# A change to a kernel

A Trainium2 kernel in raw Bass. Each change is traced through the code before it is run; then its result is given, and at the end why.

## The inputs

From the reference program:

~~~python
kernel_name = 'mk_perceiver_d2_seqx_r8_4fb63a'
~~~

The reference program's inputs, by name, type and shape:

~~~text
x: float32 [4, 128, 128]
ctx_1024: float32 [4, 2048, 128]
mask_BxS2_bk1: bool [4, 2048]
L0_xattn_Wq: float32 [128, 128]
L0_xattn_bq: float32 [128]
L0_xattn_Wk: float32 [128, 128]
L0_xattn_bk: float32 [128]
L0_xattn_Wv: float32 [128, 128]
L0_xattn_bv: float32 [128]
L0_xattn_Wo: float32 [128, 128]
L0_xattn_bo: float32 [128]
L0_attn_ln_w: float32 [128]
L0_attn_ln_b: float32 [128]
L0_attn_qkv_w: float32 [384, 128]
L0_attn_qkv_b: float32 [384]
L0_attn_out_w: float32 [128, 128]
L0_attn_out_b: float32 [128]
L0_ffn_wqkv: float32 [2, 128, 1536]
L0_ffn_q_scale: float32 [2, 64]
L0_ffn_k_scale: float32 [2, 64]
L0_ffn_wo: float32 [2, 512, 128]
L0_ffn_ln_g: float32 [2, 128]
L0_ffn_ln_b: float32 [2, 128]
L0_ffn_w1: float32 [2, 128, 682]
L0_ffn_b1: float32 [2, 682]
L0_ffn_w2: float32 [2, 341, 128]
L0_ffn_b2: float32 [2, 128]
L1_xattn_Wq: float32 [128, 128]
L1_xattn_bq: float32 [128]
L1_xattn_Wk: float32 [128, 128]
L1_xattn_bk: float32 [128]
L1_xattn_Wv: float32 [128, 128]
L1_xattn_bv: float32 [128]
L1_xattn_Wo: float32 [128, 128]
L1_xattn_bo: float32 [128]
L1_attn_W_spin: float32 [128, 128]
L1_attn_b_spin: float32 [128]
L1_attn_W_global: float32 [128, 128]
L1_attn_W_J: float32 [128, 128]
L1_attn_beta: float32 [1]
L1_ffn_gate_w: float32 [128, 8]
L1_ffn_sh_gate: float32 [128, 256]
L1_ffn_sh_up: float32 [128, 256]
L1_ffn_sh_down: float32 [256, 128]
L1_ffn_rt_gate: float32 [8, 128, 256]
L1_ffn_rt_up: float32 [8, 128, 256]
L1_ffn_rt_down: float32 [8, 256, 128]
~~~

## The kernel

This version passes the check below. Parts that the changes do not touch are left out, as marked.

~~~python
import concourse.bass as bass
from concourse import mybir
from contextlib import ExitStack
F32 = mybir.dt.float32
BF16 = mybir.dt.bfloat16
U8 = mybir.dt.uint8
ALU = mybir.AluOpType
ACT = mybir.ActivationFunctionType
AX = mybir.AxisListType
P = 128
B = 4
D = 128
H = 16
HD = D // H
CTX = 2048
TILES = CTX // P
PAIRS = H // 2
QUADS = H // 4
BANK = 512
CHUNKS = CTX // BANK
VW = HD + 1
STACK = 6 * HD
PART_K = (0, 0, 0, 1, 1, 2)
PART_Q = (0, 1, 2, 0, 1, 0)
MASK_ROW = 2 * STACK
KROWS_MAX = MASK_ROW + 1
KROWS_EXP = MASK_ROW + 4
MASKED = -1.0e25
SLOTS = QUADS * TILES
AHEAD = 24
MAX_PLAN = [0, 0, 0] + [2 if t in (4, 8, 12) else 1 for t in range(3, SLOTS)]
KEYS_MID_AT = (2, 4, 5, 7)
MAX_ROWS_AT = 12
FH = 8
FD = 64
INNER = FH * FD
HID = 341
HT = (128, 128, 85)
E = 8
EI = 256
def spread(ap, axis, n):
    shape = list(ap.shape)
    assert shape[axis] == 1
    shape[axis] = n
    return ap.broadcast_to(shape)
def perceiver(nc, a, out):
    ctx = ExitStack()
    with ctx:
        def sb(name, shape, dt=F32):
            return ctx.enter_context(nc.sbuf_tensor(name, shape, dt))
        sems, loads = {}, {}
        def sem(name):
            if name not in sems:
                sems[name] = ctx.enter_context(nc.semaphore(name))
            return sems[name]
        NORMS = ("xattn0", "a0", "a1", "f0", "g0", "g1", "xattn1", "s1", "m1")
        APART = {"norm_ready": ("f0",), "normT_psum": ("a0", "f0"), "normT_ready": ("a0", "f0")}
        def nth(signal, tag):
            return [t for t in NORMS if t not in APART.get(signal, ())].index(tag) + 1
# ... lines 60 to 64 left out
        k_part = [sb(f"k_part{i}", [P, CTX], BF16) for i in range(3)]
# ... lines 66 to 112 left out
        mask_bias = sb("mask_bias", [P, B * CTX // P], BF16)
# ... lines 114 to 127 left out
        HALF = PAIRS * CTX // 2
# ... lines 129 to 140 left out
        ps = ctx.enter_context(nc.psum_tensor("ps", [P, 8, BANK], F32))
        E0, OB, XB = 4, 6, 7
        k_dram = nc.dram_tensor("k_dram", (3, P, CTX), BF16, kind="Internal").ap()
        m_dram = nc.dram_tensor("m_dram", (B, CTX), BF16, kind="Internal").ap()
        q_dram = nc.dram_tensor("q_dram", (3, P, B * P), BF16, kind="Internal").ap()
        block = ctx.enter_context(nc.Block())
        def flat(ap):
            return ap.rearrange("p b q -> p (b q)")
# ... lines 149 to 211 left out
        MU = 2 * E + 2
# ... lines 213 to 243 left out
            def weigh(u):
                b, half = u // 2, u % 2
                pe.wait_ge(sem("a_exp_ready"), u + 1)
                if half == 0:
                    pe.wait_ge(sem("a_v_ready"), b + 2)
                    if b:
                        pe.wait_ge(sem("a_sums_ready"), b)
                for i in range(8):
                    h = 8 * half + i
                    last = pe.matmul(ps[32 * (h % 4):32 * (h % 4) + VW, OB, h // 4 * P:(h // 4 + 1) * P],
                                     a_v[:, b, h, :], a_probs[u % 2][:, i, :], start=True, stop=True)
                last.then_inc(sem("a_probs_used"), 1)
# ... lines 256 to 311 left out
            def weigh(b):
                pe.wait_ge(sem("f_probsTa_ready"), n + b + 1)
                pe.wait_ge(sem("f_probsTb_ready"), n + b + 1)
                if b:
                    pe.wait_ge(sem("f_oT_ready"), n + b)
                for h in range(FH):
                    last = pe.matmul(ps[FD * (h % 2):FD * (h % 2) + FD, OB, h // 2 * P:(h // 2 + 1) * P],
                                     f_v[b][:, h * FD:(h + 1) * FD], f_probsT[:, h, :], start=True, stop=True)
                last.then_inc(sem("f_o_psum"), 1)
# ... lines 321 to 432 left out
            def rows_from(bank):
                return ps[:, bank, :].rearrange("p (b q) -> p b q", b=B)
# ... lines 435 to 510 left out
            def rows_from(bank):
                return ps[:, bank, :].rearrange("p (b q) -> p b q", b=B)
# ... lines 513 to 539 left out
        def wide(v, n):
            return spread(v.rearrange("p (a b) -> p a b", b=1), 2, n)
# ... lines 542 to 753 left out
        def pool_middle1(pool, rstd_of):
            rstd_of("s1")
            rstd_of("m1")
        FREED_BY = {"T": "ctxT_ready", "K": "k_rest_ready", "V": "v_ready", "M": "max_taken"}
        @block.sync
        def _(sp):
            def load(dst, src, name):
                sp.dma_start(dst, src).then_inc(sem(name), 16)
                loads[name] = loads.get(name, 0) + 16
            def col(ap):
                return ap.rearrange("(p a) -> p a", a=1)
            def rows(ap):
                return spread(ap.rearrange("(a n) -> a n", a=1), 0, P)
            def load_context(b):
                src = a["ctx"][bass.ds(b, 1), :, :].rearrange("o (t p) d -> p (o t) d", p=P)
                for half in (slice(0, P // 2), slice(P // 2, P)):
                    sp.dma_start(ctx_in[half, :, :], src[half]).then_inc(sem("ctx_in_ready"), 16)
            def store_queries(l):
                if l:
                    sp.wait_ge(sem("qstack_ready"), 192)
                for i in range(3):
                    sp.wait_ge(sem(f"q_part{i}_ready"), l + 1)
                    sp.dma_start(q_dram[i], q_part[i][:, :]).then_inc(sem("q_stored"), 16)
            def stack_queries(l, par):
                if par == 0:
                    sp.wait_ge(sem("q_stored"), 48 * (l + 1))
                    sp.wait_ge(sem("qstack_cleared"), 2)
                for r in range(6):
                    lo = (2 * r + par) * HD
                    src = q_dram[PART_Q[r]].rearrange("(j e d) n -> e d j n", e=2, d=HD)[par]
                    sp.dma_start(qstack[lo:lo + HD, :, par, :, :].rearrange("d j b q -> d j (b q)"), src)\
                      .then_inc(sem("qstack_ready"), 16)
            def stack_rows(i, parity, lo, hi):
                for r in range(6):
                    if PART_K[r] == i:
                        dst = kstack[2 * HD * r:2 * HD * (r + 1), bass.ds(parity, 1), lo:hi, :]
                        src = k_dram[i][lo * 2 * HD:hi * 2 * HD].rearrange("(j p) n -> p j n", p=2 * HD)
                        sp.dma_start(dst.rearrange("p o j n -> p (o j) n"), src)\
                          .then_inc(sem("first_k_stacked" if hi == 2 else "kstack_ready"), 16)
            def stack_keys(n, parity):
                sp.wait_ge(sem("kstack_ready"), n * 96)
                for i in range(3):
                    per = (2, 4, 1)[i]
                    sp.wait_ge(sem(f"k_part{i}_ready"), n * per + per)
                    sp.dma_start(k_dram[i], k_part[i][:, :]).then_inc(sem("k_stored"), 16)
                    sp.wait_ge(sem("k_stored"), n * 48 + 16 * (i + 1))
                    stack_rows(i, parity, 0, PAIRS)
            def store_first_keys(i, group):
                sp.wait_ge(sem(f"k_part{i}_ready"), (2, 4, 1)[i])
                rows = (slice(0, 4 * HD), slice(4 * HD, P))[group]
                sp.dma_start(k_dram[i][rows], k_part[i][rows, :]).then_inc(sem(("first_k_stored", "k_stored")[group]), 16)
            def stack_first_keys(group):
                sp.wait_ge(sem(("first_k_stored", "k_stored")[group]), 48)
                for i in range(3):
                    stack_rows(i, 0, *((0, 2), (2, PAIRS))[group])
            def stack_mask(b, parity):
                src = spread(m_dram[bass.ds(b, 1), :].rearrange("o (a n) -> o a n", a=1), 1, PAIRS)
                dst = kstack[MASK_ROW:MASK_ROW + 1, bass.ds(parity, 1), :, :].rearrange("d o j n -> d (o j) n")
                sp.dma_start(dst, src).then_inc(sem("mask_stacked"), 16)
            def rows_under(parities):
                times = len(parities) * PAIRS * CTX // BANK
                src = spread(row_init[MASK_ROW:KROWS_EXP, :].rearrange("d (a n) -> d a n", a=1), 1, times)
                dst = kstack[MASK_ROW:KROWS_EXP, parities[0]:, :, :].rearrange("d o j (c n) -> d (o j c) n", n=BANK)
                sp.dma_start(dst, src).then_inc(sem("rows_stacked"), 16)
            def cross_weights(l):
                for n in ("k", "q", "v", "o"):
                    src = a[f"L{l}_xattn_b{n}"]
                    load(wx[l][n][:, :], a[f"L{l}_xattn_W{n}"], f"w_{n}{l}")
                    load(bx[l][n][:, :], col(src) if n in "qk" else rows(src), f"w_{n}{l}")
            def weights_after():
                cross_weights(1)
                load(wqkv0[:, :], a["L0_attn_qkv_wT"], "w_a0")
                load(bqkv0[:, :], rows(a["L0_attn_qkv_b"]), "w_a0")
                load(wout0[:, :], a["L0_attn_out_wT"], "w_a0")
                load(bout0[:, :], rows(a["L0_attn_out_b"]), "w_a0")
                load(lnw0[:, :], col(a["L0_attn_ln_w"]), "w_a0")
                load(lnb0[:, :], col(a["L0_attn_ln_b"]), "w_a0")
                load(headmask[:, :], a["c_headmask"], "w_a0")
                load(rot[:, :, :], a["c_rot"], "w_rot")
                for l in range(2):
                    for i, n in enumerate(("q", "k")):
                        s = a[f"L0_ffn_{n}_scale"][l]
                        load(rot_scale[:, l, 2 * i, :], rows(s), "w_rot")
                        load(rot_scale[:, l, 2 * i + 1, 0:32], rows(s[32:64]), "w_rot")
                        load(rot_scale[:, l, 2 * i + 1, 32:64], rows(s[0:32]), "w_rot")
                load(band[:, :], a["c_band"], "w_rot")
                load(shift[:, :], a["c_shift"], "w_f0")
                for l in range(2):
                    load(wqkvf[:, l, :], a["L0_ffn_wqkv"][l], "w_f0")
                    load(wof[:, l, :, :], a["L0_ffn_wo"][l].rearrange("(t p) n -> p t n", p=P), "w_f0")
                    load(w1f[:, l, :], a["L0_ffn_w1"][l], "w_f0")
                    load(w2f[:, l, 0:2, :], a["L0_ffn_w2"][l, 0:2 * P, :].rearrange("(t p) n -> p t n", p=P), "w_f0")
                    load(w2f[0:HT[2], l, 2, :], a["L0_ffn_w2"][l, 2 * P:HID, :], "w_f0")
                    load(lgf[:, l:l + 1], col(a["L0_ffn_ln_g"][l]), "w_f0")
                    load(lbf[:, l:l + 1], col(a["L0_ffn_ln_b"][l]), "w_f0")
                    load(b2f[:, l, :], rows(a["L0_ffn_b2"][l]), "w_f0")
                    for ag in range(2):
                        for m in range(3):
                            lo = ag * HID + m * P
                            load(b1f[0:HT[m], l, ag, m:m + 1], col(a["L0_ffn_b1"][l, lo:lo + HT[m]]), "w_f0")
                load(wspin[:, :], a["L1_attn_W_spinT"], "w_a1")
                load(bspin_col[:, :], col(a["L1_attn_b_spin"]), "w_a1")
                load(bspin_row[:, :], rows(a["L1_attn_b_spin"]), "w_a1")
                load(wglob[:, :], a["L1_attn_W_globalT"], "w_a1")
                load(wj[:, :], a["L1_attn_W_JT"], "w_a1")
                load(beta[:, :], rows(a["L1_attn_beta"]), "w_a1")
                load(wgate[:, :], a["L1_ffn_gate_w"], "w_m1")
                load(erank[:, :, :], spread(a["c_erank"].rearrange("(a b) e -> a b e", a=1), 0, P), "w_m1")
# ... lines 862 to 865 left out
            load(mask_u8[:, :], a["mask"].rearrange("(p f) -> p f", p=P), "mask_loaded")
            sp.wait_ge(sem("row_init_ready"), 2)
            rows_under((0, 1))
            for l in range(2):
                n0 = B * l
                if l:
                    sp.wait_ge(sem("q_part2_ready"), 2)
                    rows_under((1,))
                store_queries(l)
                if l == 0:
                    store_first_keys(0, 0)
                stack_queries(l, 0)
                if l == 0:
                    store_first_keys(1, 0)
                    store_first_keys(2, 0)
                stack_queries(l, 1)
                if l:
                    sp.wait_ge(sem("rows_stacked"), 32)
                if l == 0:
                    stack_first_keys(0)
                    for i in range(3):
                        store_first_keys(i, 1)
                    stack_first_keys(1)
                with sp.Fori(0, B - 1) as b:
                    sp.wait_ge(sem("ctxT_psum"), b * 2 + (2 * n0 + 2))
                    load_context(b + 1)
                    nxt_parity = sp.snap((b + 1) % 2)
                    if l:
                        sp.wait_ge(sem("k_part0_ready"), b * 2 + (2 * n0 + 4))
                        stack_mask(b + 1, nxt_parity)
                    stack_keys(b + (n0 + 1), nxt_parity)
                if l == 0:
                    sp.wait_ge(sem("ctxT_psum"), 2 * B)
                    load_context(0)
                    sp.wait_ge(sem("mask_bias_ready"), 1)
                    sp.dma_start(m_dram.rearrange("b (p f) -> (b p) f", p=P // B), mask_bias[:, :])\
                      .then_inc(sem("mask_stored"), 16)
                    weights_after()
                    sp.wait_ge(sem("k_part0_ready"), 2 * B + 2)
                    sp.wait_ge(sem("mask_stored"), 16)
                    stack_mask(0, 0)
                    stack_keys(B, 0)
            sp.wait_ge(sem("v_psum"), 4 * B)
            load(gate_up[:, 0, :, :], a["L1_ffn_rt_gate"].rearrange("e k n -> k e n"), "w_e")
            load(gate_up[:, 1, :, :], a["L1_ffn_rt_up"].rearrange("e k n -> k e n"), "w_e")
# ... lines 911 to 918 left out
        def _(pe):
            def transposes(src, bank, ready, count, name):
                pe.wait_ge(sem(ready), count)
                for b in range(B):
                    last = pe.transpose(ps[:, bank, b * P:(b + 1) * P], src[:, b, :], ident[:, :])
                last.then_inc(sem(name), 1)
# ... lines 925 to 928 left out
            def transpose_context(n, prev):
                for u in range(2):
                    bank = free_pair(prev)
                    if u == 0:
                        pe.wait_ge(sem("ctx_in_ready"), n * 32 + 32)
                    for t in range(8):
                        last = pe.transpose(ps[:, bank + t // 4, (t % 4) * P:(t % 4 + 1) * P],
                                            ctx_in[:, 8 * u + t, :], ident[:, :])
                    last.then_inc(sem("ctxT_psum"), 1)
                    prev.append([("T", n * 2 + (u + 1))])
            def project_keys(l, n, prev):
                for u in range(2):
                    bank = free_pair(prev)
                    pe.wait_ge(sem("ctxT_ready"), n * 2 + (u + 1))
                    for c in range(2):
                        lo = (2 * u + c) * BANK
                        last = pe.matmul(ps[:, bank + c, :], wx[l]["k"][:, :], ctxT[:, lo:lo + BANK],
                                         start=True, stop=True)
                    last.then_inc(sem("k_psum"), 1)
                    prev.append([("K", n * 2 + (u + 1))])
            def project_values(l, n, prev, halves=(0, 1)):
                for u in halves:
                    bank = free_pair(prev)
                    for t in range(8):
                        tile = 8 * u + t
                        last = pe.matmul(ps[:, bank + t // 4, (t % 4) * P:(t % 4 + 1) * P],
                                         ctxT[:, tile * P:(tile + 1) * P], wx[l]["v"][:, :], start=True, stop=True)
                    last.then_inc(sem("v_psum"), 1)
                    prev.append([("V", n * 2 + (u + 1))])
            def max_chunk(n, b, parity, j, c, prev, first=False):
                i, k = c // 4, c % 4
                if c % 2 == 0:
                    free_pair(prev)
                bank = 2 * (len(prev) % 2) + c % 2
                if j == 0 and c == 0 and not first:
                    pe.wait_ge(sem("kstack_ready"), n * 96 + 96)
                pair, half = 2 * j + i // 2, i % 2
                last = pe.matmul(ps[:, bank, :], qstack[0:KROWS_MAX, pair, half, b, :],
                                 kstack[0:KROWS_MAX, parity, pair, k * BANK:(k + 1) * BANK], start=True, stop=True)
                if c % 2:
                    last.then_inc(sem("max_psum"), 1)
                    prev.append([("M", n * 32 + (8 * j + c // 2 + 1))])
            def max_rows(n, j, first=False):
                pe.wait_ge(sem("neg_split_ready"), n * 4 + (j + 1))
                if first:
                    pe.wait_ge(sem("consts_ready"), 1)
                for i in range(4):
                    last = pe.matmul(ps[MASK_ROW:KROWS_EXP, XB, i * P:(i + 1) * P], neg_split[:, i, :], ident_bf[:, :],
                                     start=True, stop=True)
                last.then_inc(sem("max_rows_psum"), 1)
            def weigh(n, s):
                j, t = s // TILES, s % TILES
                pe.wait_ge(sem("exp_ready"), n * 64 + (s + 1))
                if t == 0 and j >= 1:
                    pe.wait_ge(sem("sums_ready"), n * 4 + j)
                for i in range(4):
                    last = pe.matmul(ps[32 * i:32 * i + VW, OB, 0:P], vones[:, t, 4 * j + i, :],
                                     probs[:, s % 4, i, :], start=(t == 0), stop=(t == TILES - 1))
                last.then_inc(sem("probs_used"), 1)
            def transpose_sums(n, j):
                pe.wait_ge(sem("sums_ready"), n * 4 + (j + 1))
                pe.transpose(ps[:, XB, 0:P], sums[:, :], ident[:, :]).then_inc(sem("sumsT_psum"), 1)
            def second_pass(l, n, b, parity, nxt, prev):
                g = AHEAD
                for s in range(SLOTS):
                    j, t = s // TILES, s % TILES
                    if t == 0:
                        pe.wait_ge(sem("max_rows_ready"), n * 4 + (j + 1))
                    if s >= 2:
                        pe.wait_ge(sem("exp_ready"), n * 64 + (s - 1))
                    for p in range(2):
                        pair = 2 * j + p
                        last = pe.matmul(ps[:, E0 + s % 2, p * 2 * P:(p + 1) * 2 * P],
                                         kstack[0:KROWS_EXP, parity, pair, t * P:(t + 1) * P],
                                         qstack[0:KROWS_EXP, pair, :, b, :], start=True, stop=True)
                    last.then_inc(sem("scores_psum"), 1)
                    for _ in range(MAX_PLAN[s]):
                        if g < SLOTS:
                            max_chunk(n, b, parity, g // 16, g % 16, prev)
                        elif nxt is not None and g < SLOTS + AHEAD:
                            if l and g == SLOTS:
                                pe.wait_ge(sem("mask_stacked"), b * 16 + 32)
                            max_chunk(*nxt, g // 16 - QUADS, g % 16, prev)
                        g += 1
                    if s == 1:
                        pe.wait_ge(sem("v_ready"), n * 2 + 2)
                    if s >= 1:
                        weigh(n, s - 1)
                    if t == 3 and j >= 1:
                        transpose_sums(n, j - 1)
                    if t == MAX_ROWS_AT:
                        if j < QUADS - 1:
                            max_rows(n, j + 1)
                        elif nxt is not None:
                            max_rows(nxt[0], 0)
            def end_pass(l, n, nxt, prev):
                if nxt is not None:
                    project_values(l, nxt[0], prev, (0,))
                weigh(n, SLOTS - 1)
                if nxt is not None:
                    project_values(l, nxt[0], prev, (1,))
                else:
                    pe.wait_ge(sem("attended"), n * 4 + (QUADS - 1))
                transpose_sums(n, QUADS - 1)
            def project_out(l):
                transposes(attn_tok, XB, "attended", 16 * (l + 1), "attnT_psum")
                pe.wait_ge(sem(f"w_o{l}"), loads[f"w_o{l}"])
                pe.wait_ge(sem("attnT_ready"), l + 1)
                for b in range(B):
                    last = pe.matmul(ps[:, OB, b * P:(b + 1) * P], xnT[:, b, :], wx[l]["o"][:, :], start=True, stop=True)
                last.then_inc(sem("xo_psum"), 1)
            def cross_attention(l):
                n0 = B * l
                prev = [[], []]
                if l == 0:
                    transpose_context(n0, prev)
                if l:
                    pe.wait_ge(sem("w_v1"), loads["w_v1"])
                    project_values(l, n0, prev)
                transposes(xn, XB, "norm_ready", nth("norm_ready", f"xattn{l}"), "normT_psum")
                pe.wait_ge(sem("normT_ready"), nth("normT_ready", f"xattn{l}"))
                pe.wait_ge(sem(f"w_q{l}"), loads[f"w_q{l}"])
                pe.matmul(ps[:, OB, :], wx[l]["q"][:, :], xnT[:, :, :].rearrange("p b q -> p (b q)"),
                          start=True, stop=True).then_inc(sem("q_psum"), 1)
                if l == 0:
                    pe.wait_ge(sem("w_k0"), loads["w_k0"])
                    project_keys(l, n0, prev)
                    pe.wait_ge(sem("w_v0"), loads["w_v0"])
                    project_values(l, n0, prev)
                    pe.wait_ge(sem("first_k_stacked"), 96)
                    pe.wait_ge(sem("qstack_cleared"), 2)
                pe.wait_ge(sem("qstack_ready"), 192 * (l + 1))
                pe.wait_ge(sem("rows_stacked"), 16 * (l + 1))
                if l:
                    pe.wait_ge(sem("mask_stacked"), 16)
                for g in range(AHEAD):
                    if l == 0 and g == 16:
                        pe.wait_ge(sem("kstack_ready"), 96)
                    max_chunk(n0, 0, 0, g // 16, g % 16, prev, first=(l == 0))
                    if g == 19:
                        max_rows(n0, 0, first=(l == 0))
                def before(n):
                    return [[("V", n * 2 + 1), ("M", n * 32 + (AHEAD // 2 - 1))],
                            [("V", n * 2 + 2), ("M", n * 32 + AHEAD // 2)]]
                with pe.Fori(0, B - 1) as b:
                    n = b + n0
                    parity, nxt_parity, nb = pe.snap(b % 2), pe.snap((b + 1) % 2), pe.snap(b + 1)
                    prev = before(n)
                    transpose_context(n + 1, prev)
                    project_keys(l, n + 1, prev)
                    nxt = (n + 1, nb, nxt_parity)
                    second_pass(l, n, b, parity, nxt, prev)
                    end_pass(l, n, nxt, prev)
                    assert len(prev) % 2 == 0
                n, b, parity = n0 + B - 1, B - 1, (B - 1) % 2
                prev = before(n)
                if l == 0:
                    pe.wait_ge(sem("w_k1"), loads["w_k1"])
                    transpose_context(n + 1, prev)
                    project_keys(1, n + 1, prev)
                second_pass(l, n, b, parity, None, prev)
                end_pass(l, n, None, prev)
                project_out(l)
            pe.wait_ge(sem("w_base"), loads["w_base"])
            cross_attention(0)
# ... lines 1094 to 1097 left out
        def _(act):
            def copy(dst, src):
                return act.activation(dst, src, ACT.Copy)
            def context_rows(n, first=False):
                for u in range(2):
                    act.wait_ge(sem("ctxT_psum"), n * 2 + (u + 1))
                    if u == 0 and not first:
                        act.wait_ge(sem("v_psum"), n * 2)
                    copy(ctxT[:, u * 2 * BANK:(u + 1) * 2 * BANK],
                         ps[:, 2 * u:2 * u + 2, :].rearrange("p a c -> p (a c)")).then_inc(sem("ctxT_ready"), 1)
            def keys_high(l, n, first=False):
                for u in range(2):
                    act.wait_ge(sem("k_psum"), n * 2 + (u + 1))
                    if u == 0 and not first:
                        act.wait_ge(sem("k_stored"), n * 48)
                    act.activation(k_part[0][:, u * 2 * BANK:(u + 1) * 2 * BANK],
                                   ps[:, 2 * u:2 * u + 2, :].rearrange("p a c -> p (a c)"),
                                   ACT.Identity, bias=bx[l]["k"][:, :]).then_inc(sem("k_part0_ready"), 1)
            def keys_mid(n, c):
                act.wait_ge(sem("k_rest_ready"), n * 2 + (c // 2 + 1))
                cols = slice(c * BANK, (c + 1) * BANK)
                copy(k_part[1][:, cols], k_rest[:, cols]).then_inc(sem("k_part1_ready"), 1)
            def take_max_rows(n, b, j):
                act.wait_ge(sem("max_rows_psum"), n * 4 + (j + 1))
                for p in range(2):
                    last = copy(qstack[MASK_ROW:KROWS_EXP, 2 * j + p, :, b, :],
                                ps[MASK_ROW:KROWS_EXP, XB, p * 2 * P:(p + 1) * 2 * P]
                                .rearrange("r (h q) -> r h q", h=2))
                last.then_inc(sem("max_rows_ready"), 1)
            def take_sums(n, j):
                act.wait_ge(sem("probs_used"), n * 64 + 16 * (j + 1))
                copy(sums[:, :], ps[:, OB, 0:P]).then_inc(sem("sums_ready"), 1)
            def second_pass(n, b, nxt, nxt_keys):
                for s in range(SLOTS):
                    j, t = s // TILES, s % TILES
                    act.wait_ge(sem("scores_psum"), n * 64 + (s + 1))
                    if s >= 4:
                        act.wait_ge(sem("probs_used"), n * 64 + (s - 3))
                    act.activation(probs[:, s % 4, :, :], ps[:, E0 + s % 2, :]
                                   .rearrange("p (i q) -> p i q", i=4), ACT.Exp, scale=HD ** -0.5)\
                       .then_inc(sem("exp_ready"), 1)
                    if t == 0 and j >= 1:
                        take_sums(n, j - 1)
                    if t == MAX_ROWS_AT:
                        if j < QUADS - 1:
                            take_max_rows(n, b, j + 1)
                        elif nxt is not None:
                            take_max_rows(*nxt, 0)
                    if nxt_keys is not None and s in KEYS_MID_AT:
                        keys_mid(nxt_keys, KEYS_MID_AT.index(s))
                take_sums(n, QUADS - 1)
            def norm_rows(tag):
                act.wait_ge(sem("normT_psum"), nth("normT_psum", tag))
                copy(xnT[:, :, :], ps[:, XB, :].rearrange("p (b q) -> p b q", b=B)).then_inc(sem("normT_ready"), 1)
            def cross_attention(l):
                n0 = B * l
                if l == 0:
                    context_rows(n0, first=True)
                norm_rows(f"xattn{l}")
                if l == 0:
                    act.wait_ge(sem("w_k0"), loads["w_k0"])
                    keys_high(l, n0, first=True)
                    for c in range(CHUNKS):
                        keys_mid(n0, c)
                take_max_rows(n0, 0, 0)
                with act.Fori(0, B - 1) as b:
                    n, nb = b + n0, act.snap(b + 1)
                    context_rows(n + 1)
                    keys_high(l, n + 1)
                    second_pass(n, b, (n + 1, nb), n + 1)
                n, b = n0 + B - 1, B - 1
                if l == 0:
                    context_rows(n + 1)
                    act.wait_ge(sem("w_k1"), loads["w_k1"])
                    keys_high(1, n + 1)
                second_pass(n, b, None, n + 1 if l == 0 else None)
                act.wait_ge(sem("attnT_psum"), l + 1)
                copy(xnT[:, :, :], ps[:, XB, :].rearrange("p (b q) -> p b q", b=B)).then_inc(sem("attnT_ready"), 1)
            act.wait_ge(sem("psum_cleared"), 1)
# ... lines 1177 to 1181 left out
        def _(dve):
            chain = [0]
            def link(ins):
                chain[0] += 1
                ins.then_inc(sem("dve_chain"), 1)
                dve.wait_ge(sem("dve_chain"), chain[0])
            def norm(src, dst, tag, link=link):
                for b in range(B):
# ... lines 1190 to 1200 left out
                return last
            def values(l, n):
                for u in range(2):
                    dve.wait_ge(sem("v_psum"), n * 2 + (u + 1))
                    for c in range(2):
                        bias = spread(bx[l]["v"][:, :].rearrange("p (a n) -> p a n", a=1), 1, 4)
                        last = dve.tensor_tensor(
                            vones[:, 8 * u + 4 * c:8 * u + 4 * c + 4, :, 0:HD],
                            ps[:, 2 * u + c, :].rearrange("p (t h d) -> p t h d", t=4, h=H),
                            bias.rearrange("p t (h d) -> p t h d", h=H), ALU.add)
                    last.then_inc(sem("v_ready"), 1)
            def keys_rest(l, n, first=False):
                for u in range(2):
                    dve.wait_ge(sem("k_part0_ready"), n * 2 + (u + 1))
                    if u == 0 and not first:
                        dve.wait_ge(sem("k_part2_ready"), n)
                    cols = slice(u * 2 * BANK, (u + 1) * 2 * BANK)
                    dve.scalar_tensor_tensor(k_rest[:, cols], ps[:, 2 * u:2 * u + 2, :].rearrange("p a c -> p (a c)"),
                                             bx[l]["k"][:, :], k_part[0][:, cols], ALU.add, ALU.subtract)\
                       .then_inc(sem("k_rest_ready"), 1)
            def take_max(n, j, m):
                dve.wait_ge(sem("max_psum"), n * 32 + (8 * j + m + 1))
                bank = 2 * (m % 2)
                dve.reduce_max(max_part[:, m // 2, m % 2:m % 2 + 1],
                               ps[:, bank:bank + 2, :].rearrange("p a c -> p (a c)"), axis=AX.X)\
                   .then_inc(sem("max_taken"), 1)
# ... lines 1227 to 1236 left out
            def attend(n, b, j, link):
                dve.wait_ge(sem("sumsT_psum"), n * 4 + (j + 1))
                sumsT = ps[:, XB, 0:P].rearrange("p (i w) -> p i w", i=4)
                link(dve.reciprocal(rden[:, :], sumsT[:, :, HD]))
                dst = attn_tok[:, b, 4 * HD * j:4 * HD * (j + 1)].rearrange("p (i d) -> p i d", i=4)
                weight = spread(rden[:, :].rearrange("p (i a) -> p i a", a=1), 2, HD)
                dve.tensor_tensor(dst, sumsT[:, :, 0:HD], weight, ALU.mult).then_inc(sem("attended"), 1)
            LINKS = 4 * QUADS + QUADS
            def second_pass(n, b, n_next, link):
                for m in range(AHEAD // 2, (AHEAD + SLOTS) // 2):
                    j = m // 8
                    if m >= AHEAD // 2 + 8 and m % 8 == 6:
                        attend(n, b, j - 2, link)
                    at = (n, j) if j < QUADS else (n_next, j - QUADS) if n_next is not None else None
                    if at is not None:
                        take_max(*at, m % 8)
                        if m % 8 == 7:
                            split_max(*at, link)
            def cross_attention(l):
# ... lines 1256 to 1267 left out
                dve.tensor_tensor(q_part[2][:, :], q_rest[1], q_part[1][:, :], ALU.subtract)\
                   .then_inc(sem("q_part2_ready"), 1)
                if l == 0:
                    dve.wait_ge(sem("w_k0"), loads["w_k0"])
# ... lines 1272 to 1275 left out
                        dve.wait_ge(sem("k_part1_ready"), 2 * u + 2)
                        last = dve.tensor_tensor(k_part[2][:, cols], k_rest[:, cols], k_part[1][:, cols], ALU.subtract)
                    last.then_inc(sem("k_part2_ready"), 1)
                dve.wait_ge(sem(f"w_v{l}"), loads[f"w_v{l}"])
                values(l, n0)
                for m in range(AHEAD // 2):
                    take_max(n0, m // 8, m % 8)
                    if m == 7:
                        split_max(n0, 0, link, first=(l == 0))
                start = chain[0]
                if l == 0:
                    dve.wait_ge(sem("mask_loaded"), loads["mask_loaded"])
                    dve.tensor_scalar(mask_bias[:, :], mask_u8[:, :], 1.0, -MASKED, ALU.subtract, ALU.mult)\
                       .then_inc(sem("mask_bias_ready"), 1)
                with dve.Fori(0, B - 1) as b:
                    within = [0]
                    def link_b(ins):
                        within[0] += 1
                        ins.then_inc(sem("dve_chain"), 1)
                        dve.wait_ge(sem("dve_chain"), b * LINKS + (start + within[0]))
                    keys_rest(l, b + (n0 + 1))
                    second_pass(b + n0, b, b + (n0 + 1), link_b)
                    values(l, b + (n0 + 1))
                    attend(b + n0, b, QUADS - 1, link_b)
                    assert within[0] == LINKS, within
                chain[0] += (B - 1) * LINKS
                if l == 0:
                    dve.wait_ge(sem("w_k1"), loads["w_k1"])
                    keys_rest(1, n0 + B)
                second_pass(n0 + B - 1, B - 1, None, link)
                attend(n0 + B - 1, B - 1, QUADS - 1, link)
                dve.wait_ge(sem(f"w_o{l}"), loads[f"w_o{l}"])
                dve.wait_ge(sem("xo_psum"), l + 1)
                bias = spread(bx[l]["o"][:, :].rearrange("p (a n) -> p a n", a=1), 1, B)
# ... lines 1310 to 1324 left out
        def _(pool):
            def alone(ins, name, count):
                ins.then_inc(sem(name), 1)
                pool.wait_ge(sem(name), count)
            def rstd_of(tag):
                pool.wait_ge(sem("norm_var"), nth("norm_var", tag))
                alone(pool.tensor_tensor(rstd[:, :], veps[:, :], half_neg[:, :], ALU.pow),
                      "norm_rstd", nth("norm_rstd", tag))
            def split_keys(n):
                pool.wait_ge(sem("k_stored"), n * 48)
                pool.wait_ge(sem("k_part1_ready"), n * 4 + 4)
                alone(pool.tensor_tensor(k_part[2][:, :], k_rest[:, :], k_part[1][:, :], ALU.subtract),
                      "k_part2_ready", n + 1)
            def cross_attention(l):
                if l:
                    rstd_of("xattn1")
                with pool.Fori(0, B - 1) as b:
                    split_keys(b + (B * l + 1))
                if l == 0:
                    split_keys(B)
# ... lines 1345 to 1357 left out
_TRANSPOSED = ("L0_attn_qkv_w", "L0_attn_out_w", "L1_attn_W_spin", "L1_attn_W_global", "L1_attn_W_J")
def _constants(np):
# ... lines 1360 to 1371 left out
    return {
# ... lines 1373 to 1377 left out
        "c_erank": np.tile(np.arange(E, 0, -1, dtype=np.float32), (B, 1)),
    }
def kernel(**inputs):
# ... lines 1381 to 1396 left out
    for name, v in host.items():
        arrays[f"in_{name}"] = v
        aps[name] = nc.dram_tensor(f"in_{name}", v.shape, mybir.dt.from_np(v.dtype), kind="ExternalInput").ap()
    out = nc.dram_tensor("out_0", (B, P, D), F32, kind="ExternalOutput").ap()
# ... lines 1401 to 1404 left out
~~~

## The check

Each version is built for the chip and then run in the instruction-level simulator with its race detector on. The run must end, and the outputs must be finite and agree with the reference within bounds. A version can fail by a data race, a semaphore race, a deadlock, NaN or inf, wrong values, a read of memory that it has not written, or a refusal by the build. The simulator fills memory that was never written with NaN and refuses most reads of bytes that still belong to an earlier tile.

## Change 1, to the kernel above

~~~diff
--- before.py
+++ after.py
@@ -755,6 +755,8 @@
             rstd_of("s1")
             rstd_of("m1")
         FREED_BY = {"T": "ctxT_ready", "K": "k_rest_ready", "V": "v_ready", "M": "max_taken"}
+        def stored(n):
+            return n * 48 + 32
         @block.sync
         def _(sp):
             def load(dst, src, name):
@@ -796,16 +798,11 @@
                     per = (2, 4, 1)[i]
                     sp.wait_ge(sem(f"k_part{i}_ready"), n * per + per)
                     sp.dma_start(k_dram[i], k_part[i][:, :]).then_inc(sem("k_stored"), 16)
-                    sp.wait_ge(sem("k_stored"), n * 48 + 16 * (i + 1))
+                    sp.wait_ge(sem("k_stored"), stored(n - 1) + 16 * (i + 1))
                     stack_rows(i, parity, 0, PAIRS)
-            def store_first_keys(i, group):
+            def store_first_keys(i, rows, name):
                 sp.wait_ge(sem(f"k_part{i}_ready"), (2, 4, 1)[i])
-                rows = (slice(0, 4 * HD), slice(4 * HD, P))[group]
-                sp.dma_start(k_dram[i][rows], k_part[i][rows, :]).then_inc(sem(("first_k_stored", "k_stored")[group]), 16)
-            def stack_first_keys(group):
-                sp.wait_ge(sem(("first_k_stored", "k_stored")[group]), 48)
-                for i in range(3):
-                    stack_rows(i, 0, *((0, 2), (2, PAIRS))[group])
+                sp.dma_start(k_dram[i][rows], k_part[i][rows, :]).then_inc(sem(name), 16)
             def stack_mask(b, parity):
                 src = spread(m_dram[bass.ds(b, 1), :].rearrange("o (a n) -> o a n", a=1), 1, PAIRS)
                 dst = kstack[MASK_ROW:MASK_ROW + 1, bass.ds(parity, 1), :, :].rearrange("d o j n -> d (o j) n")
@@ -821,7 +818,6 @@
                     load(wx[l][n][:, :], a[f"L{l}_xattn_W{n}"], f"w_{n}{l}")
                     load(bx[l][n][:, :], col(src) if n in "qk" else rows(src), f"w_{n}{l}")
             def weights_after():
-                cross_weights(1)
                 load(wqkv0[:, :], a["L0_attn_qkv_wT"], "w_a0")
                 load(bqkv0[:, :], rows(a["L0_attn_qkv_b"]), "w_a0")
                 load(wout0[:, :], a["L0_attn_out_wT"], "w_a0")
@@ -866,45 +862,55 @@
             load(mask_u8[:, :], a["mask"].rearrange("(p f) -> p f", p=P), "mask_loaded")
             sp.wait_ge(sem("row_init_ready"), 2)
             rows_under((0, 1))
-            for l in range(2):
-                n0 = B * l
-                if l:
-                    sp.wait_ge(sem("q_part2_ready"), 2)
-                    rows_under((1,))
-                store_queries(l)
-                if l == 0:
-                    store_first_keys(0, 0)
-                stack_queries(l, 0)
-                if l == 0:
-                    store_first_keys(1, 0)
-                    store_first_keys(2, 0)
-                stack_queries(l, 1)
-                if l:
-                    sp.wait_ge(sem("rows_stacked"), 32)
-                if l == 0:
-                    stack_first_keys(0)
-                    for i in range(3):
-                        store_first_keys(i, 1)
-                    stack_first_keys(1)
-                with sp.Fori(0, B - 1) as b:
-                    sp.wait_ge(sem("ctxT_psum"), b * 2 + (2 * n0 + 2))
-                    load_context(b + 1)
-                    nxt_parity = sp.snap((b + 1) % 2)
-                    if l:
-                        sp.wait_ge(sem("k_part0_ready"), b * 2 + (2 * n0 + 4))
-                        stack_mask(b + 1, nxt_parity)
-                    stack_keys(b + (n0 + 1), nxt_parity)
-                if l == 0:
-                    sp.wait_ge(sem("ctxT_psum"), 2 * B)
-                    load_context(0)
-                    sp.wait_ge(sem("mask_bias_ready"), 1)
-                    sp.dma_start(m_dram.rearrange("b (p f) -> (b p) f", p=P // B), mask_bias[:, :])\
-                      .then_inc(sem("mask_stored"), 16)
-                    weights_after()
-                    sp.wait_ge(sem("k_part0_ready"), 2 * B + 2)
-                    sp.wait_ge(sem("mask_stored"), 16)
-                    stack_mask(0, 0)
-                    stack_keys(B, 0)
+            first, others = slice(0, 4 * HD), slice(4 * HD, P)
+            sp.wait_ge(sem("ctxT_psum"), 2)
+            load_context(1)
+            store_queries(0)
+            store_first_keys(0, slice(0, P), "part0_stored")
+            stack_queries(0, 0)
+            for i in (1, 2):
+                store_first_keys(i, first, "first_k_stored")
+            stack_queries(0, 1)
+            sp.wait_ge(sem("part0_stored"), 16)
+            sp.wait_ge(sem("first_k_stored"), 32)
+            for i in range(3):
+                stack_rows(i, 0, 0, 2)
+            for i in (1, 2):
+                store_first_keys(i, others, "k_stored")
+            sp.wait_ge(sem("k_stored"), stored(0))
+            for i in range(3):
+                stack_rows(i, 0, 2, PAIRS)
+            sp.wait_ge(sem("ctxT_psum"), 4)
+            load_context(2)
+            cross_weights(1)
+            with sp.Fori(0, B - 1) as b:
+                stack_keys(b + 1, sp.snap((b + 1) % 2))
+                sp.wait_ge(sem("ctxT_psum"), b * 2 + 6)
+                load_context(sp.snap((b + 3) % 4))
+            sp.wait_ge(sem("mask_bias_ready"), 1)
+            sp.dma_start(m_dram.rearrange("b (p f) -> (b p) f", p=P // B), mask_bias[:, :])\
+              .then_inc(sem("mask_stored"), 16)
+            weights_after()
+            sp.wait_ge(sem("k_part0_ready"), 2 * B + 2)
+            sp.wait_ge(sem("mask_stored"), 16)
+            stack_mask(0, 0)
+            stack_keys(B, 0)
+            store_queries(1)
+            rows_under((1,))
+            stack_queries(1, 0)
+            stack_queries(1, 1)
+            load_context(2)
+            sp.wait_ge(sem("rows_stacked"), 32)
+            def stack_next(b):
+                parity = (b + 1) % 2 if isinstance(b, int) else sp.snap((b + 1) % 2)
+                sp.wait_ge(sem("k_part0_ready"), b * 2 + (2 * B + 4))
+                stack_mask(b + 1, parity)
+                stack_keys(b + (B + 1), parity)
+            stack_next(0)
+            sp.wait_ge(sem("ctxT_psum"), 2 * (B + 3))
+            load_context(3)
+            with sp.Fori(1, B - 1) as b:
+                stack_next(b)
             sp.wait_ge(sem("v_psum"), 4 * B)
             load(gate_up[:, 0, :, :], a["L1_ffn_rt_gate"].rearrange("e k n -> k e n"), "w_e")
             load(gate_up[:, 1, :, :], a["L1_ffn_rt_up"].rearrange("e k n -> k e n"), "w_e")
@@ -1021,15 +1027,19 @@
                             max_rows(n, j + 1)
                         elif nxt is not None:
                             max_rows(nxt[0], 0)
-            def end_pass(l, n, nxt, prev):
-                if nxt is not None:
-                    project_values(l, nxt[0], prev, (0,))
+            def end_pass(n, prev, l_values=None, l_context=None, l_keys=None):
+                if l_values is not None:
+                    project_values(l_values, n + 1, prev, (0,))
                 weigh(n, SLOTS - 1)
-                if nxt is not None:
-                    project_values(l, nxt[0], prev, (1,))
+                if l_values is not None:
+                    project_values(l_values, n + 1, prev, (1,))
                 else:
                     pe.wait_ge(sem("attended"), n * 4 + (QUADS - 1))
                 transpose_sums(n, QUADS - 1)
+                if l_context is not None:
+                    transpose_context(n + 2, prev)
+                if l_keys is not None:
+                    project_keys(l_keys, n + 2, prev)
             def project_out(l):
                 transposes(attn_tok, XB, "attended", 16 * (l + 1), "attnT_psum")
                 pe.wait_ge(sem(f"w_o{l}"), loads[f"w_o{l}"])
@@ -1043,8 +1053,8 @@
                 if l == 0:
                     transpose_context(n0, prev)
                 if l:
-                    pe.wait_ge(sem("w_v1"), loads["w_v1"])
-                    project_values(l, n0, prev)
+                    pe.wait_ge(sem("mask_stacked"), 16)
+                    project_keys(1, n0 + 1, prev)
                 transposes(xn, XB, "norm_ready", nth("norm_ready", f"xattn{l}"), "normT_psum")
                 pe.wait_ge(sem("normT_ready"), nth("normT_ready", f"xattn{l}"))
                 pe.wait_ge(sem(f"w_q{l}"), loads[f"w_q{l}"])
@@ -1055,39 +1065,43 @@
                     project_keys(l, n0, prev)
                     pe.wait_ge(sem("w_v0"), loads["w_v0"])
                     project_values(l, n0, prev)
+                    transpose_context(1, prev)
+                    project_keys(l, 1, prev)
                     pe.wait_ge(sem("first_k_stacked"), 96)
                     pe.wait_ge(sem("qstack_cleared"), 2)
                 pe.wait_ge(sem("qstack_ready"), 192 * (l + 1))
                 pe.wait_ge(sem("rows_stacked"), 16 * (l + 1))
-                if l:
-                    pe.wait_ge(sem("mask_stacked"), 16)
                 for g in range(AHEAD):
                     if l == 0 and g == 16:
                         pe.wait_ge(sem("kstack_ready"), 96)
                     max_chunk(n0, 0, 0, g // 16, g % 16, prev, first=(l == 0))
                     if g == 19:
                         max_rows(n0, 0, first=(l == 0))
-                def before(n):
-                    return [[("V", n * 2 + 1), ("M", n * 32 + (AHEAD // 2 - 1))],
-                            [("V", n * 2 + 2), ("M", n * 32 + AHEAD // 2)]]
-                with pe.Fori(0, B - 1) as b:
+                with pe.Fori(0, B - 2) as b:
                     n = b + n0
                     parity, nxt_parity, nb = pe.snap(b % 2), pe.snap((b + 1) % 2), pe.snap(b + 1)
-                    prev = before(n)
-                    transpose_context(n + 1, prev)
-                    project_keys(l, n + 1, prev)
+                    prev = [[("K", n * 2 + 3), ("M", n * 32 + (AHEAD // 2 - 1))],
+                            [("K", n * 2 + 4), ("M", n * 32 + AHEAD // 2)]]
                     nxt = (n + 1, nb, nxt_parity)
                     second_pass(l, n, b, parity, nxt, prev)
-                    end_pass(l, n, nxt, prev)
+                    end_pass(n, prev, l, l, l)
                     assert len(prev) % 2 == 0
-                n, b, parity = n0 + B - 1, B - 1, (B - 1) % 2
-                prev = before(n)
+                n = n0 + B - 2
+                prev = [[("K", n * 2 + 3)], [("K", n * 2 + 4)]]
+                second_pass(l, n, B - 2, 0, (n + 1, B - 1, 1), prev)
                 if l == 0:
                     pe.wait_ge(sem("w_k1"), loads["w_k1"])
-                    transpose_context(n + 1, prev)
-                    project_keys(1, n + 1, prev)
-                second_pass(l, n, b, parity, None, prev)
-                end_pass(l, n, None, prev)
+                    end_pass(n, prev, 0, 1, 1)
+                else:
+                    end_pass(n, prev, 1)
+                n = n0 + B - 1
+                second_pass(l, n, B - 1, 1, None, prev)
+                if l == 0:
+                    pe.wait_ge(sem("w_v1"), loads["w_v1"])
+                    pe.wait_ge(sem("attended"), n * 4 + (QUADS - 1))
+                    end_pass(n, prev, 1, 1)
+                else:
+                    end_pass(n, prev)
                 project_out(l)
             pe.wait_ge(sem("w_base"), loads["w_base"])
             cross_attention(0)
@@ -1109,12 +1123,17 @@
                 for u in range(2):
                     act.wait_ge(sem("k_psum"), n * 2 + (u + 1))
                     if u == 0 and not first:
-                        act.wait_ge(sem("k_stored"), n * 48)
+                        if first is None:
+                            act.wait_ge(sem("part0_stored"), 16)
+                        else:
+                            act.wait_ge(sem("k_stored"), stored(n - 1))
                     act.activation(k_part[0][:, u * 2 * BANK:(u + 1) * 2 * BANK],
                                    ps[:, 2 * u:2 * u + 2, :].rearrange("p a c -> p (a c)"),
                                    ACT.Identity, bias=bx[l]["k"][:, :]).then_inc(sem("k_part0_ready"), 1)
-            def keys_mid(n, c):
+            def keys_mid(n, c, first=False):
                 act.wait_ge(sem("k_rest_ready"), n * 2 + (c // 2 + 1))
+                if c == 0 and not first:
+                    act.wait_ge(sem("k_stored"), stored(n - 1))
                 cols = slice(c * BANK, (c + 1) * BANK)
                 copy(k_part[1][:, cols], k_rest[:, cols]).then_inc(sem("k_part1_ready"), 1)
             def take_max_rows(n, b, j):
@@ -1153,24 +1172,32 @@
                 n0 = B * l
                 if l == 0:
                     context_rows(n0, first=True)
+                else:
+                    keys_high(1, n0 + 1)
                 norm_rows(f"xattn{l}")
                 if l == 0:
                     act.wait_ge(sem("w_k0"), loads["w_k0"])
                     keys_high(l, n0, first=True)
                     for c in range(CHUNKS):
-                        keys_mid(n0, c)
+                        keys_mid(n0, c, first=True)
+                    context_rows(1)
+                    keys_high(l, 1, first=None)
                 take_max_rows(n0, 0, 0)
-                with act.Fori(0, B - 1) as b:
+                with act.Fori(0, B - 2) as b:
                     n, nb = b + n0, act.snap(b + 1)
-                    context_rows(n + 1)
-                    keys_high(l, n + 1)
                     second_pass(n, b, (n + 1, nb), n + 1)
-                n, b = n0 + B - 1, B - 1
+                    context_rows(n + 2)
+                    keys_high(l, n + 2)
+                n = n0 + B - 2
+                second_pass(n, B - 2, (n + 1, B - 1), n + 1)
                 if l == 0:
-                    context_rows(n + 1)
                     act.wait_ge(sem("w_k1"), loads["w_k1"])
-                    keys_high(1, n + 1)
-                second_pass(n, b, None, n + 1 if l == 0 else None)
+                    context_rows(n + 2)
+                    keys_high(1, n + 2)
+                n = n0 + B - 1
+                second_pass(n, B - 1, None, n + 1 if l == 0 else None)
+                if l == 0:
+                    context_rows(n + 2)
                 act.wait_ge(sem("attnT_psum"), l + 1)
                 copy(xnT[:, :, :], ps[:, XB, :].rearrange("p (b q) -> p b q", b=B)).then_inc(sem("attnT_ready"), 1)
             act.wait_ge(sem("psum_cleared"), 1)
@@ -1276,8 +1303,10 @@
                         dve.wait_ge(sem("k_part1_ready"), 2 * u + 2)
                         last = dve.tensor_tensor(k_part[2][:, cols], k_rest[:, cols], k_part[1][:, cols], ALU.subtract)
                     last.then_inc(sem("k_part2_ready"), 1)
-                dve.wait_ge(sem(f"w_v{l}"), loads[f"w_v{l}"])
-                values(l, n0)
+                if l == 0:
+                    dve.wait_ge(sem("w_v0"), loads["w_v0"])
+                    values(l, n0)
+                keys_rest(l, n0 + 1)
                 for m in range(AHEAD // 2):
                     take_max(n0, m // 8, m % 8)
                     if m == 7:
@@ -1287,23 +1316,31 @@
                     dve.wait_ge(sem("mask_loaded"), loads["mask_loaded"])
                     dve.tensor_scalar(mask_bias[:, :], mask_u8[:, :], 1.0, -MASKED, ALU.subtract, ALU.mult)\
                        .then_inc(sem("mask_bias_ready"), 1)
-                with dve.Fori(0, B - 1) as b:
+                with dve.Fori(0, B - 2) as b:
                     within = [0]
                     def link_b(ins):
                         within[0] += 1
                         ins.then_inc(sem("dve_chain"), 1)
                         dve.wait_ge(sem("dve_chain"), b * LINKS + (start + within[0]))
-                    keys_rest(l, b + (n0 + 1))
                     second_pass(b + n0, b, b + (n0 + 1), link_b)
                     values(l, b + (n0 + 1))
                     attend(b + n0, b, QUADS - 1, link_b)
+                    keys_rest(l, b + (n0 + 2))
                     assert within[0] == LINKS, within
-                chain[0] += (B - 1) * LINKS
+                chain[0] += (B - 2) * LINKS
+                n = n0 + B - 2
+                second_pass(n, B - 2, n + 1, link)
+                values(l, n + 1)
+                attend(n, B - 2, QUADS - 1, link)
                 if l == 0:
                     dve.wait_ge(sem("w_k1"), loads["w_k1"])
-                    keys_rest(1, n0 + B)
-                second_pass(n0 + B - 1, B - 1, None, link)
-                attend(n0 + B - 1, B - 1, QUADS - 1, link)
+                    keys_rest(1, n + 2)
+                n = n0 + B - 1
+                second_pass(n, B - 1, None, link)
+                if l == 0:
+                    dve.wait_ge(sem("w_v1"), loads["w_v1"])
+                    values(1, n + 1)
+                attend(n, B - 1, QUADS - 1, link)
                 dve.wait_ge(sem(f"w_o{l}"), loads[f"w_o{l}"])
                 dve.wait_ge(sem("xo_psum"), l + 1)
                 bias = spread(bx[l]["o"][:, :].rearrange("p (a n) -> p a n", a=1), 1, B)
@@ -1331,7 +1368,7 @@
                 alone(pool.tensor_tensor(rstd[:, :], veps[:, :], half_neg[:, :], ALU.pow),
                       "norm_rstd", nth("norm_rstd", tag))
             def split_keys(n):
-                pool.wait_ge(sem("k_stored"), n * 48)
+                pool.wait_ge(sem("k_stored"), stored(n - 1))
                 pool.wait_ge(sem("k_part1_ready"), n * 4 + 4)
                 alone(pool.tensor_tensor(k_part[2][:, :], k_rest[:, :], k_part[1][:, :], ALU.subtract),
                       "k_part2_ready", n + 1)
~~~

### Trace

1. The diff, in order.
- `stored(n)` = 48n+32 replaces the `k_stored` thresholds.
- `store_first_keys` takes rows and a semaphore name; `stack_first_keys` goes. Part 0 is stored whole under `part0_stored`.
- The SP program is unrolled: contexts load earlier, `cross_weights(1)` moves ahead, layer 1 is peeled with `stack_next`.
- PE: `end_pass` adds values, context and keys of later batches; keys of n=1 are projected before `wait_ge(sem("first_k_stacked"), 96)`; layer 1 starts with keys of n=5. PSUM banks 0-3 are concerned.
- ACT: `keys_high` has a third case, `keys_mid` a store wait; the loops are peeled.
- DVE: `keys_rest` comes a loop trip earlier, still between the same two passes; `values(1, 4)` moves to the end of layer 0.
- Pool: the `split_keys` threshold.

2. Do the counts of `k_stored` agree? The prologue adds 16 each for parts 1 and 2 under `others`: 32 = `stored(0)`. `stack_keys(1)` waits for 48, 64, 80 = `stored(1)`. `stack_keys(4)` ends at 224 = `stored(4)`, and `stack_keys(7)` at 368. Each later store is waited for before the next one on that semaphore, so the counts close. `kstack_ready` gets six increments of 16 from pairs 2 to 7, so 96 per batch still holds.

3. Can `k_part` be overwritten early? `keys_high(l, 1, first=None)` waits for `part0_stored` 16, and ACT has already passed `keys_mid(0, c)`, whose `k_rest_ready` 2 shows DVE finished reading part 0. `keys_mid(1, 0)` waits for `k_stored` 32. SP waits for `first_k_stored` 32 before issuing those stores, so both row groups of part 1 are out. Pool waits for the same 32 before part 2. `keys_rest(1)` waits for `k_part2_ready` 1. These SBUF reuses close.

4. Context loads. Load 1 follows `ctxT_psum` 2 and load 2 follows 4. Loop trips: b=0 waits for 6 and loads 3; b=1 waits for 8 and loads 0; b=2 waits for 10 and loads 1. That makes six loads, `ctx_in_ready` 192, which is what transposing n=5 needs (5*32+32). The next `load_context(2)` has no direct `ctxT_psum` 12 wait, but `store_queries(1)` waits for queries that come through PE's layer-1 `q_psum`, after the transpose of n=5. Load 3 waits for 14, the transpose of n=6. Closed.

5. PSUM banks. Layer 0's prologue appends T, K, V, T, K in pairs, then 12 maxima: an even length. A full pass appends 32 maxima, the last pass 20; `end_pass` appends two at a time. Thus u=0 remains on banks 0-1 and u=1 on banks 2-3. At loop entry K is `n*2+3` and `n*2+4`, the keys of n+1, with M 11 and 12. In layer 1 `project_keys(1, 5)` starts with an empty `prev`, but waits for `ctxT_ready` 11 and 12, which release the banks of the transposed n=5. The body of `free_pair` is left out; what `FREED_BY` names supports this.

6. Does the end of layer 0 hang? PE waits for `attended` 15; DVE's last `second_pass` attends j=0, 1, 2 at m=22, 30, 38, giving 15 before `values(1, 4)`. PE then projects V(4), DVE takes it, PE transposes n=5, and ACT's `context_rows(5)` needs `v_psum` 10, which V(4) gives. `w_v1` and `w_k1` come from the earlier `cross_weights(1)`. No cycle appears. Whether `carve` lays anything over `vones`, now live through the middle, is in lines left out.

7. Layer 1 stacking. `stack_mask(2, 0)` waits for `k_part0_ready` 14, the keys of n=6, projected after pass 4 read parity 0. `stack_mask(3, 1)` waits for 16, after pass 5. Mask counts 16, 32, 48, 64 match PE's `b*16 + 32`. Closed.

8. Now the DRAM buffer `k_dram`. The prologue issues `stack_rows(i, 0, 0, 2)`, reading `k_dram[i][0:32]`, with increments on `first_k_stacked`. SP never waits on that semaphore; only PE does. SP next stores rows 32 to 127 of parts 1 and 2, issues `stack_rows(i, 0, 2, PAIRS)` and enters the loop. What orders the first read of `k_dram[0][0:32]` against the write in `stack_keys(1)`, `sp.dma_start(k_dram[i], k_part[i][:, :])`?

9. The waits before that write are `kstack_ready` 96, met by the six transfers of pairs 2 to 7 alone, and `k_part0_ready` 4. The latter comes from ACT's `keys_high(0, 1)`, after `k_psum` 4 and `part0_stored` 16. PE's `project_keys(l, 1, prev)` is now placed before `pe.wait_ge(sem("first_k_stacked"), 96)`. In the version before, keys of n=1 were projected inside the loop, after that wait, so `k_part0_ready` 4 carried the completion; now it does not.

10. Do other SP waits carry it? `part0_stored`, `first_k_stored` and `k_stored` 32 count stores. `ctxT_psum` 4 comes from `transpose_context(1, prev)`, also before PE's wait; `ctxT_psum` 6 comes only after `stack_keys(1)`. So none does.

11. Might queue order serve, since all are SP transfers? The Trainium skill's DMA page says that nothing orders DMAs across the 16 engines and that completion is not FIFO per issuing engine; completion of an earlier read is promised only within one engine's queue. The read of a [16, 2, 2048] pattern and the write of a [128, 2048] part are split differently, so one row can be read and rewritten by different engines. The later transfers' `kstack_ready` 96 does not speak for the earlier ones.

12. Parts 1 and 2: `k_part1_ready` 8 needs `keys_mid(1, 3)` inside ACT's `second_pass(0)`, after `take_max_rows(0, 0, 0)`, which needs PE's `max_rows` at g=19, past `first_k_stacked` 96. These stores are ordered. Only part 0 is exposed.

13. Weighing: counts, banks, contexts and parities close. What stands is the unordered pair on `k_dram[0]` rows 0 to 31, on the first trip of SP's layer-0 loop. Data would usually arrive in time, so wrong values are less likely than a report by the race detector. A pass remains possible if the detector takes one issuer's transfers as ordered. The forecast is a data race.

Verdict before the run: it fails with a data race (chance of passing: 30 in 100).

### Result

The version passed the check.

## Why change 1 passed

A near version failed with a semaphore race:

~~~text
SemaphoreRace: PE (I-4560) waits for semaphore $136 mask_stacked >= 16, which can be met by SP (I-290) (incremented it to 16) and also by SP (I-333) (incremented it to 32): on hardware the wait may pass after either.
~~~

From that version to this one:

~~~diff
--- before.py
+++ after.py
@@ -1054,4 +1054,5 @@
                     transpose_context(n0, prev)
                 if l:
+                    pe.wait_ge(sem("mask_stacked"), 16)
                     project_keys(1, n0 + 1, prev)
                 transposes(xn, XB, "norm_ready", nth("norm_ready", f"xattn{l}"), "normT_psum")
@@ -1071,6 +1072,4 @@
                 pe.wait_ge(sem("qstack_ready"), 192 * (l + 1))
                 pe.wait_ge(sem("rows_stacked"), 16 * (l + 1))
-                if l:
-                    pe.wait_ge(sem("mask_stacked"), 16)
                 for g in range(AHEAD):
                     if l == 0 and g == 16:
~~~

The easiest place to break is the count of `mask_stacked`. SP runs `stack_mask(0, 0)`, which takes it to 16. In `stack_next(0)` it runs a second mask transfer, which takes it to 32 and waits for `k_part0_ready` 0*2 + (2*4 + 4) = 12. That value comes from ACT's `keys_high(1, n0 + 1)`, which needs both `k_psum` increments of PE's `project_keys(1, n0 + 1, prev)`.

Here `pe.wait_ge(sem("mask_stacked"), 16)` stands before that projection. The second increment therefore depends on PE having passed the wait, and only the first can satisfy it.

The near version had the wait after `rows_stacked`, behind the projection. By then `k_part0_ready` 12 could already have released SP, so 16 could be met by I-290 or I-333, as the message says. The message reports one wait met by different increments; they race because the second is ordered neither after the wait nor after the first.

The `k_dram[0]` rows that the trace suspected are protected too. `stack_keys(1)` waits for `kstack_ready` 96, all six later transfers. Both groups of `stack_rows` have 16 as the slowest dimension on each side, so by the Trainium skill's DMA page each uses all 16 engines; it also states that a later descriptor's completion means earlier ones on that engine's queue have finished reading. Which rule the checker used is not printed.

On a chip. No chip run of this version is shown, and a pass in the simulator leaves that open.

The trace in hindsight. Step 11 went wrong: "The later transfers' `kstack_ready` 96 does not speak for the earlier ones." It does for their reads. The step had just cited the promise about reads within one engine's queue, but compared the first read with the `stack_keys` write instead of with the later `stack_rows` reads on the same SP queue. The code showed enough: `rearrange("(j p) n -> p j n", p=2 * HD)` gives 16 for pairs 0 to 1 and for pairs 2 to 7 alike, and 96 is exactly six full increments. Step 10's "So none does" makes the same error: `k_stored` 32 counts two stores of 96 partitions each, which SP issues after the first reads and which also use all 16 engines, so that wait vouches for those reads as well. Step 13 inherits the error.

Step 1 never listed the moved `pe.wait_ge(sem("mask_stacked"), 16)`. Step 7 checked that the mask counts match, not whether 32 could arrive before PE waited for 16. Following `k_part0_ready` 12 back through `keys_high` to `project_keys(1, n0 + 1, prev)` would have shown the order.

To carry over. When a projection is hoisted over a semaphore wait, check whether it releases the next increment of that same semaphore. For a DRAM buffer reread and then rewritten, ask whether a completed later transfer on the same engines and queue already vouches for the earlier reads.
